# A change to a kernel

A Trainium2 kernel in raw Bass. Each change is traced through the code before it is run; then its result is given, and at the end why.

## The inputs

From the reference program:

~~~python
kernel_name = 'mk_prb_d2_jaxref_r8_7fa0b8'
~~~

The reference program's inputs, by name, type and shape:

~~~text
L0_attn_x: float32 [8, 512, 128]
L0_attn_Wk: float32 [128, 128]
L0_attn_Wq: float32 [128, 128]
L0_attn_Wv: float32 [128, 128]
L0_attn_Wo: float32 [128, 128]
L0_attn_bo: float32 [128]
L0_attn_kln_w: float32 [8]
L0_attn_kln_b: float32 [8]
L0_attn_qln_w: float32 [8]
L0_attn_qln_b: float32 [8]
L0_ffn_norm_gamma: float32 [128]
L0_ffn_slot_norm_gamma: float32 [128]
L0_ffn_slot_embeds: float32 [8, 64, 128]
L0_ffn_w1: float32 [8, 128, 512]
L0_ffn_b1: float32 [8, 512]
L0_ffn_w2: float32 [8, 512, 128]
L0_ffn_b2: float32 [8, 128]
L1_attn_w_q12: float32 [128, 256]
L1_attn_w_k12: float32 [128, 256]
L1_attn_w_v: float32 [128, 128]
L1_attn_lambda_q1: float32 [128]
L1_attn_lambda_k1: float32 [128]
L1_attn_lambda_q2: float32 [128]
L1_attn_lambda_k2: float32 [128]
L1_ffn_ln1_weight: float32 [128]
L1_ffn_ln1_bias: float32 [128]
L1_ffn_ln2_weight: float32 [128]
L1_ffn_ln2_bias: float32 [128]
L1_ffn_qkv_weight: float32 [256, 128]
L1_ffn_proj_weight: float32 [128, 128]
L1_ffn_router_weight: float32 [128, 8]
L1_ffn_moe_w1: float32 [8, 128, 512]
L1_ffn_moe_w2: float32 [8, 512, 128]
~~~

## The kernel

This version passes the check below. Parts that the changes do not touch are left out, as marked.

~~~python
from contextlib import ExitStack
import concourse.bass as bass
from concourse import mybir
ALU = mybir.AluOpType
ACT = mybir.ActivationFunctionType
F32 = mybir.dt.float32
F32R = mybir.dt.float32r
BF16 = mybir.dt.bfloat16
I32 = mybir.dt.int32
X = mybir.AxisListType.X
P = 128
B, T, D = 8, 512, 128
NT = T // P
TILES = B * NT
H, HD = 16, 8
# ... lines 16 to 29 left out
        self.eng, self.sem, self.start, self.n, self.it, self.per = eng, sem, 0, 0, 0, 0
# ... lines 31 to 35 left out
    def link(self, ins):
        self.n += 1
        ins.then_inc(self.sem, 1)
        self.eng.wait_ge(self.sem, self.it * self.per + (self.start + self.n))
def at(half, par, per, n):
    return half * (2 * per) + (par * per + n)
G = 4
NG = H // G
PART_AT = ((slice(0, 3), slice(3, 6, 2), 4), (slice(2, 5), slice(1, 6, 4), 0))
MAX_AT = 6 * HD
SL = 32
QL = 64
class Rounds:
    def __init__(self, times, ahead, period, length, streams):
        items, self.early, self.period = [], set(), period
        for time, item in times:
# ... lines 52 to 55 left out
        self.order = [item for _, item in sorted(items)]
        self.streams = {name: [x for x in self.order if belongs(x)] for name, belongs in streams.items()}
    def place(self, stream, it, item):
# ... lines 59 to 63 left out
        item = (kind, g % self.period, i)
# ... lines 65 to 68 left out
    def place_before(self, stream, item, step, first, last=False):
# ... lines 70 to 78 left out
    def value(self, stream, it, item, earlier):
        length = len(self.streams[stream])
        n = self.streams[stream].index(item) + 1 if earlier else self.place(stream, it, item)
        return it * length + ((1 if earlier else 2) * length + n)
class Skip:
    def __init__(self, rounds, eng, sem, stream, times=1):
        self.eng, self.sem, self.names, self.times = eng, sem, rounds.streams[stream], times
        self.early = rounds.early
        self.past(-len(self.names))
    def past(self, given):
# ... lines 89 to 91 left out
        if n > given:
            if given > 0:
                self.eng.wait_ge(self.sem, self.times * (len(self.names) + given))
            self.eng.sem_inc(self.sem, self.times * (n - given))
    def after(self, item):
        self.past(self.names.index(item) + 1)
AHEAD = 16.5
PG = 2 * NG
# ... lines 100 to 104 left out
def item_times():
    for g in range(PG):
        for kind, times in OF_GROUP.items():
            for i, time in enumerate(times):
                yield 8 * g + time, (kind, g, i)
        if g % NG == NG - 1:
            for kind, time in OF_LAST_GROUP.items():
                yield 8 * g + time, (kind, g, 0)
    for b in range(PG // NG):
        for kind, times in OF_BATCH.items():
            for n, time in enumerate(times):
                yield 8 * NG * b + time, (kind, b, n)
B_ROUNDS = Rounds(item_times(), AHEAD, PG, 8 * PG, {
    "q": lambda x: x[0] == "q", "k": lambda x: x[0] == "k", "unit": lambda x: x[0] in "qk",
    "m": lambda x: x[0] == "m", "pv": lambda x: x[0] == "pv", "ot": lambda x: x[0] == "pv" and x[2] == NT - 1,
    "rows": lambda x: x[0] == "q" and x[2] == 7, "misc": lambda x: x[0] in "KQZOAW",
# ... lines 121 to 126 stand in the diff
    for b in range(2):
        t0 = 8 * b
        yield t0 - 4.0, ("g", b, 0)
# ... lines 130 to 136 left out
C_ROUNDS = Rounds(c_item_times(), 3.45, 2, 16, {
# ... lines 138 to 198 left out
class Plan:
    def __init__(self, times, streams):
        times = list(times)
        self.order = [item for _, item in sorted(times)]
        self.act_order = [item for _, item in sorted((time + EXP_LATER * (item[0] == "s"), item) for time, item in times)]
        self.streams = {name: [x for x in self.order if x[0] in kinds] for name, kinds in streams.items()}
# ... lines 205 to 218 left out
G_ROUNDS = Rounds(g_item_times(), 0, 2, 12, {
    "t": lambda x: x[0] == "t", "h": lambda x: x[0] == "h", "y": lambda x: x[0] == "y"})
def build(nc, x_in, wqkv_in, wo_in, bo_in, qlnw_in, qlnb_in, klnw_in, klnb_in, gam_in, sgam_in, slots_in,
# ... lines 222 to 224 left out
    with ctx:
        def sb(name, shape, dt=F32, at=None):
            return (at or ctx).enter_context(nc.sbuf_tensor(name, shape, dt))
        def sem(name):
            return ctx.enter_context(nc.semaphore(name))
        pair01 = [ctx.enter_context(nc.psum_tensor(f"banks{i}", [P, 2, 512], F32)) for i in range(4)]
        bank = [pair01[i // 2][:, i % 2, :] for i in range(8)]
# ... lines 232 to 268 left out
        C = lambda name, shape, dt=F32: sb("C_" + name, shape, dt, at=memC)
# ... lines 270 to 288 left out
        csum, crs = C("csum", [P, TILES + 2 * NT]), C("crs", [P, TILES])
        eo = C("eo", [P, B, 4, D])
        cst = C("cst", [P, 2, 4, T])
# ... lines 292 to 296 left out
        C_tp, C_ta, C_td = sem("C_turned_in_psum"), sem("C_turned_act"), sem("C_turned_dve")
        C_lg, C_mx, C_ex, C_sc = sem("C_logits"), sem("C_max"), sem("C_exp"), sem("C_scaled")
        C_sp, C_ss2 = sem("C_slots_psum"), sem("C_slots_sbuf")
# ... lines 300 to 303 left out
        C_pp, C_ps = sem("C_pair_psum"), sem("C_pair_sbuf")
        C_st, C_op, C_os = [sem("C_staged_even"), sem("C_staged_odd")], sem("C_out_psum"), sem("C_out_sbuf")
# ... lines 306 to 313 left out
        ln8 = Bm("ln8", [P, 4, HD])
        n1 = Bm("n1", [P, NT, D])
        qs, ks = Bm("qs", [P, 2, NT, H * QL], BF16), Bm("ks", [P, 2, NT, H * QL], BF16)
        vp = Bm("vp", [P, 2, NT, H * SL])
        kp = Bm("kp", [P, NG, 2, 2, T], BF16)
        kt_ = Bm("kt", [P, 2, 2, T], BF16)
        qt1, qt2 = Bm("qt1", [P, 2, 2, T], BF16), Bm("qt2", [P, 2, 2, T], BF16)
        mneg = Bm("mneg", [P, 2, NT, G])
        pt = Bm("pt", [P, G, NT * (NT + 1) // 2 * P])
        ot = Bm("ot", [P, 2, T])
# ... lines 324 to 330 stand in the diff
        B_s1, B_mx, B_m = sem("B_scores_q"), sem("B_max"), sem("B_max_in_q")
        B_s2, B_ex = sem("B_scores_k"), sem("B_exp")
        B_md, B_pv, B_ot = sem("B_masked"), sem("B_pv"), sem("B_o_in_sbuf")
        B_end = sem("B_over")
        memB.close()
        comb_dram = nc.dram_tensor("comb_dram", (B, P, 4 * T), F32, kind="Internal").ap()
        memQ.close()
        memD = ctx.enter_context(ExitStack())
        Dm = lambda name, shape, dt=F32, at=memD: sb("D_" + name, shape, dt, at=at)
# ... lines 340 to 430 left out
        def _(sp):
# ... lines 432 to 435 left out
            sp.dma_start(bo[:], bo_in.partition_broadcast(P)).then_inc(s_w, 16)
            sp.dma_start(b1[:], b1_in).then_inc(s_w, 16)
            sp.dma_start(b2[:], b2_in).then_inc(s_w, 16)
            def expert_weights(pr, par):
                sp.dma_start(w1[:, par, :], w1_in[bass.ds(pr * (2 * P) + par * P, P), :]).then_inc(C_w[par], 16)
# ... lines 441 to 444 left out
            with sp.Fori(0, B // 2) as hb:
                for par in range(2):
                    sp.wait_ge(C_ta, C_ROUNDS.passed("ta", hb, False, "u", par, 3))
                    sp.dma_start(comb_dram[bass.ds(hb * 2 + par, 1)].squeeze(0),
                                 comb[:, par, :, :].rearrange("p m n -> p (m n)")).then_inc(C_cw[par], 16)
            with sp.Fori(1, EXP // 2) as pr:
                for par in range(2):
                    sp.wait_ge(C_ep, at(pr, par, 1, 0))
# ... lines 453 to 470 stand in the diff
                        rows = slice(QL * r, QL * r + QL)
                        sp.dma_start(kp[rows, g % NG, :, r, :], kt_[rows, g % 2]).then_inc(B_kp[g % NG], 16)
# ... lines 473 to 475 left out
            with sp.Fori(0, B // 2 - 1) as it:
# ... lines 477 to 480 left out
            sp.sem_inc(B_end, 1)
# ... lines 482 to 487 left out
            for n in range(4):
                sp.dma_start(lam[:, n, :], lams_in[n, :].partition_broadcast(P)).then_inc(D_in, 16)
# ... lines 490 to 499 left out
            def load_weights(pr, par):
                sp.dma_start(gw1[:, par, :], mw1_in[bass.ds(pr * (2 * P) + par * P, P), :]).then_inc(G_w[par], 16)
# ... lines 502 to 511 left out
            sp.sem_inc(G_zf, 2)
            with sp.Fori(1, EXP // 2) as pr:
                for par in range(2):
                    sp.wait_ge(G_tp, G_ROUNDS.passed("t", pr - 1, False, "t", par, 2))
                    sp.wait_ge(G_id, at(pr, par, 1, 0) - 1)
# ... lines 517 to 520 left out
                    sp.sem_inc(G_zf, 1)
            sp.wait_ge(G_x[0], 16 * (EXP // 2))
            sp.sem_inc(G_x[0], 16)
            sp.wait_ge(G_w[0], 32 * (EXP // 2))
            sp.sem_inc(G_w[0], 32)
            with sp.Fori(0, B) as b:
                sp.wait_ge(G_xr, b + 1)
                sp.dma_start(out[bass.ds(b * T, T), :].rearrange("(i p) d -> p i d", p=P),
                             x[:, bass.ds(b * NT, NT), :]).then_inc(s_out, 16)
            sp.wait_ge(s_out, 16 * B)
        @block.gpsimd
        def _(pool):
# ... lines 533 to 540 left out
                            pattern=[[-1, P]], channel_multiplier=1).then_inc(s_const, 1)
            for n in range(TILES):
                pool.wait_ge(A_qs, n + 1)
# ... lines 544 to 550 stand in the diff
            own.link(g.tensor_copy(identb[:], ident[:]))
            own.link(g.memset(mask_q[:], 0.0))
            own.link(g.affine_select(out=mask_q[:], in_=mask_q[:], compare_op=ALU.is_ge, fill=NEG, base=0,
                                     pattern=[[-1, P]], channel_multiplier=1))
            g.memset(qs[:], 0.0)
# ... lines 556 to 563 stand in the diff
                own.link(g.tensor_scalar(lnw[:, n].rearrange("p (h c) -> p h c", c=HD), ln8[:, n:n + 1, :].broadcast_to([P, H, HD]),
                                         float(HD) ** -0.5 if n == 0 else 1.0, 0.0, ALU.mult, ALU.add))
                own.link(g.tensor_scalar(lnb[:, n].rearrange("p (h c) -> p h c", c=HD), ln8[:, 2 + n:3 + n, :].broadcast_to([P, H, HD]),
                                         float(HD) ** -0.5 if n == 0 else 1.0, 0.0, ALU.mult, ALU.add))
            pool.wait_ge(B_const, 1)
            def pool_round(it, first, last=False):
                skips = Skip(B_ROUNDS, pool, B_md, "m") if first else None
                def masked(item):
                    _, g_, kt = item
                    pool.wait_ge(B_ex, B_ROUNDS.passed("k", it, item in EARLY, "k", g_, 2 * kt + 1))
                    pool.sem_inc(turns, 1)
# ... lines 575 to 577 left out
                def normed(item, n, padded, ready):
                    _, b, step = item
                    ahead = item in EARLY
                    i0 = (it + ahead) * (2 * NT) + b * NT
                    dst = padded[:, b].rearrange("p t (h s) -> p (t h) s", s=QL)
                    if step == 0:
                        pool.wait_ge(B_mf, B_ROUNDS.passed("misc", it, ahead, "KZ"[1 - n], NG * b + NG - 1 - PG, 0))
                        pool.sem_inc(turns, 1)
# ... lines 586 to 591 left out
                    elif step < 3:
                        pool.sem_inc(turns, 1)
                        own.link(g.tensor_tensor(n1[:], n1[:], (lnw, lnb)[step - 1][:, n].unsqueeze(1)
                                                 .broadcast_to([P, NT, D]), (ALU.mult, ALU.add)[step - 1]))
                    else:
                        pool.sem_inc(turns, 1)
                        flat = n1[:].rearrange("p t (h c) -> p (t h) c", c=HD)
                        parts = dst[:, :, 0:6 * HD].rearrange("p h (a c) -> p h a c", c=HD)
                        if step == 3 or step == 5:
                            at_ = PART_AT[n][(step - 3) // 2]
                            own.link(g.tensor_copy(parts[:, :, at_], flat.unsqueeze(2).broadcast_to(
                                [P, NT * H, len(range(6)[at_]), HD])))
                        elif step == 4:
                            own.link(g.tensor_tensor(flat, flat, parts[:, :, 2], ALU.subtract))
# ... lines 606 to 616 stand in the diff
                            skips.after(item)
                    elif kind == "nk":
                        normed(item, 1, ks, B_ks)
                    elif kind == "nq":
                        normed(item, 0, qs, B_qs)
                    elif kind == "nv":
                        pool.wait_ge(B_pv, B_ROUNDS.passed("pv", it, ahead, "pv", NG * b + NG - 1 - PG, NT - 1))
                        pool.sem_inc(turns, 1)
                        i0 = (it + ahead) * (2 * NT) + b * NT
                        for t in range(NT):
                            ins = g.tensor_copy(vp[:, b, t, :].rearrange("p (h s) -> p h s", s=SL)[:, :, 0:HD],
# ... lines 628 to 630 left out
                    else:
                        if first:
                            pool.wait_ge(C_os, NT * (b + 1) + 4)
                        xb = x[:, bass.ds((it + ahead) * (2 * NT) + b * NT, NT), :]
                        g.tensor_tensor(xb, xb, bo[:].unsqueeze(1).broadcast_to([P, NT, D]), ALU.add).then_inc(B_bo, 1)
# ... lines 636 to 641 left out
            pool.sem_inc(B_end, 1)
# ... lines 643 to 648 left out
            g.tensor_scalar(wqk[:, 0:2 * D], wqk[:, 0:2 * D], DSCALE, 0.0, ALU.mult, ALU.add).then_inc(D_wq, 1)
# ... lines 650 to 659 left out
            def group_products(k, n):
# ... lines 661 to 671 left out
                g.tensor_tensor(prod[:, off:off + w].rearrange("p (t g c) -> p t g c", t=s_ + 1, g=2),
                                qv.broadcast_to([P, s_ + 1, 2, 64]), kv.broadcast_to([P, s_ + 1, 2, 64]),
                                ALU.mult).then_inc(D_ps, 1)
# ... lines 675 to 678 left out
            def group_values(k, n):
# ... lines 680 to 688 left out
                for gg in range(2):
                    g.tensor_tensor(
# ... lines 691 to 693 left out
                        vv.rearrange("p s j (k c) -> p (j k) c s", c=HD), ALU.mult).then_inc(D_pv, 1)
# ... lines 695 to 745 left out
        def _(dve):
# ... lines 747 to 807 left out
            def dve_round_c(it, first):
                skips = {"g": Skip(C_ROUNDS, dve, C_xg, "g"), "l": Skip(C_ROUNDS, dve, C_mx, "l"),
                         "c": Skip(C_ROUNDS, dve, C_sc, "c"), "u": Skip(C_ROUNDS, dve, C_td, "td")} if first else None
                for item in C_ROUNDS.order:
                    kind, b, u = item
                    ahead = item in C_ROUNDS.early
                    if first and not ahead:
                        continue
                    def wait(sem_, stream, *what):
                        dve.wait_ge(sem_, C_ROUNDS.passed(stream, it, ahead, *what))
                    if kind == "g":
# ... lines 819 to 826 left out
                        dve.sem_inc(C_xg, 1)
# ... lines 828 to 836 left out
                    elif kind == "u" and u >= 4:
# ... lines 838 to 840 left out
                        v.tensor_copy(disp[:, :, (u - 4) * P:(u - 3) * P],
                                      bank[C_TURN_BANKS[C_ROUNDS.streams["turn"].index(item) % 3]][:].rearrange(
                                          "p (t n) -> p t n", t=NT)).then_inc(C_td, 1)
# ... lines 844 to 852 left out
            v.reciprocal(crs[:], csum[:, 0:TILES]).then_inc(C_crs, 1)
            v.reciprocal(rst8[:], rst8[:]).then_inc(A_done, 1)
            dve.wait_ge(s_w, 16 * 4)
            dve.sem_inc(C_pp, 2)
            with dve.Fori(0, EXP // 2) as pr:
                for par in range(2):
                    dve.wait_ge(C_ep, at(pr, par, 1, 1) + 1)
                    if par == 0:
                        dve.wait_ge(C_pp, pr * 2 + 2)
                    v.tensor_scalar(pair[:, :, par * SLOTS:(par + 1) * SLOTS],
# ... lines 863 to 876 stand in the diff
                    _, g, i = item
                    qt, hp = divmod(i, 2)
                    dve.wait_ge(B_s1, B_ROUNDS.passed("q", it, item in EARLY, "q", g, i))
                    v.tensor_reduce(mneg[:, g % 2, qt, 2 * hp:2 * hp + 2], banks2[pair_of_banks(item)][:, :, 0:(qt + 1) * P],
                                    X, ALU.max, negate=True).then_inc(B_mx, 1)
                def max_rows(item):
                    _, g, i = item
                    dve.wait_ge(B_mx, B_ROUNDS.passed("q", it, item in EARLY, "q", g, i))
# ... lines 885 to 888 left out
                def normalise(g):
                    dve.wait_ge(B_mf, B_ROUNDS.passed("misc", it, False, "O", g, 0))
                    o = bank[6][:].rearrange("p (t h s) -> p t h s", t=NT, h=G)
                    own.link(v.reciprocal(orc[:], o[:, :, :, HD]))
                    if g % NG == 0:
                        dve.wait_ge(B_mf, B_ROUNDS.passed("misc", it, False, "A", g - 1, 0))
# ... lines 895 to 898 left out
                    dve.sem_inc(B_me, 1)
                def residual(g):
                    dve.wait_ge(B_mf, B_ROUNDS.passed("misc", it, False, "W", g, 0))
                    dve.wait_ge(B_bo, at(it, g // NG, 1, 1))
                    xb = x[:, bass.ds(it * (2 * NT) + (g // NG) * NT, NT), :].rearrange("p t d -> p (t d)")
                    own.link(v.tensor_tensor(xb, bank[6][:], xb, ALU.add))
                    dve.sem_inc(B_me, 1)
                    i0 = it * (2 * NT) + (g // NG) * NT
                    for t in range(NT):
                        ins = v.bn_stats(bn6[:, t, :], x[:, bass.ds(i0 + t, 1), :].squeeze(1))
                    own.link(ins)
                    dve.sem_inc(turns, 1)
                    for t in range(NT):
# ... lines 912 to 922 stand in the diff
                        if i == 7:
                            max_rows(item)
# ... lines 925 to 931 left out
            with dve.Fori(0, B // 2 - 1) as it:
# ... lines 933 to 936 left out
            dve.sem_inc(B_end, 1)
# ... lines 938 to 942 left out
            v.tensor_tensor(var2[:], var2[:], st[:, 0:TILES, 1], ALU.mult).then_inc(D_var, 1)
# ... lines 944 to 947 left out
            def norm_rows(q):
# ... lines 949 to 952 left out
                if q >= 2:
                    dve.wait_ge(D_mf, D_PLAN.nth("misc", "L", q - 2, 0))
# ... lines 955 to 972 left out
            def difference(b, t):
# ... lines 974 to 980 left out
                v.scalar_tensor_tensor(out=pr_[:, u, :], in0=pr_[:, u + 1, :], scalar=dco[:, t % 2:t % 2 + 1],
                                       in1=pr_[:, u, :], op0=ALU.mult, op1=ALU.add).then_inc(D_df, 1)
            def outputs(b):
                dve.wait_ge(D_wf, D_PLAN.nth("w", "w", b, NT - 1))
                v.tensor_tensor(od[:, b * NT:(b + 1) * NT, :], bank[0][:].rearrange("p (t d) -> p t d", d=D),
                                dinv[:, b % 2, :, 0:1].broadcast_to([P, NT, D]), ALU.mult).then_inc(D_oe, 1)
            def group_scores(k, n):
# ... lines 988 to 993 left out
                v.tensor_reduce(sc[:, par, n, :, 0:s_ + 1].rearrange("p h t -> p t h"),
                                prod[:, off:off + (s_ + 1) * P].rearrange("p (t h c) -> p t h c", h=H, c=HD),
                                X, ALU.add).then_inc(D_sr, 1)
# ... lines 997 to 1003 left out
            def group_outputs(k, n):
# ... lines 1005 to 1007 left out
                v.tensor_reduce(gun[:, n, :], prodv[:, off:off + (s_ + 1) * P].rearrange("p (c t) -> p c t", c=P),
                                X, ALU.add).then_inc(D_gr, 1)
# ... lines 1010 to 1048 left out
            def choose(hq):
                h, tiles = hq % 2, slice(hq * 2 * NT, (hq + 1) * 2 * NT)
# ... lines 1051 to 1060 left out
            def place_rows(hq):
                h, tiles = hq % 2, slice(hq * 2 * NT, (hq + 1) * 2 * NT)
# ... lines 1063 to 1126 left out
            def dve_round_g(it, first):
                skips = {"t": Skip(G_ROUNDS, dve, G_ts, "t"), "y": Skip(G_ROUNDS, dve, G_ys, "y")} if first else None
                for item in G_ROUNDS.order:
# ... lines 1130 to 1132 left out
                    ahead = item in G_ROUNDS.early
# ... lines 1134 to 1163 left out
            with dve.Fori(0, B // 2) as hb:
                own.loop(hb, 2 * 2)
                for par in range(2):
                    dve.wait_ge(G_bk[par], hb * 32 + 32)
                    for k in range(2):
                        for t in range(NT):
                            i = hb * (2 * NT) + (par * NT + t)
                            xi = x[:, bass.ds(i, 1), :].squeeze(1)
# ... lines 1172 to 1174 left out
                    dve.sem_inc(G_bu, 1)
                    dve.sem_inc(G_xr, 1)
            own.end_loop(B // 2)
        @block.scalar
        def _(act):
# ... lines 1180 to 1182 left out
            act.dma_start(gam[:], gam_in.partition_broadcast(P)).then_inc(C_in, 16)
            act.dma_start(sgam[:], sgam_in.partition_broadcast(P)).then_inc(C_in, 16)
            act.dma_start(se[:], slots_in.rearrange("(i p) d -> p i d", p=P)).then_inc(C_in, 16)
            act.wait_ge(s_const, 2)
            def turned(pair):
# ... lines 1188 to 1218 left out
            a.activation(rst8[:], rst8[:], ACT.Sqrt, bias=eps[:, 0:1], scale=1.0 / HD).then_inc(A_sd, 1)
            for par in range(2):
                act.sem_inc(C_cw[par], 16)
            def act_round_c(it, first):
                skips = {"l": Skip(C_ROUNDS, act, C_ex, "l"), "s": Skip(C_ROUNDS, act, C_ss2, "s"),
                         "ta": Skip(C_ROUNDS, act, C_ta, "ta")} if first else None
                for item in C_ROUNDS.order:
                    kind, b, u = item
                    ahead = item in C_ROUNDS.early
                    if kind in "gc" or (kind == "u" and u >= 4) or (first and not ahead):
                        continue
                    def wait(sem_, stream, *what):
                        act.wait_ge(sem_, C_ROUNDS.passed(stream, it, ahead, *what))
                    if kind in "xu":
                        wait(C_tp, "turn", kind, b, u)
                        src = bank[C_TURN_BANKS[C_ROUNDS.streams["turn"].index(item) % 3]][:]
                        if kind == "x":
                            a.copy(xgT[:, b, :], src).then_inc(C_ta, 1)
                        else:
                            if u == 0:
                                act.wait_ge(C_cw[b], it * 16 + 16 * (1 + ahead))
                            a.copy(comb[:, b, :, u * P:(u + 1) * P], src.rearrange("p (m n) -> p m n", m=4)
                                   ).then_inc(C_ta, 1)
                    elif kind == "l":
                        wait(C_mx, "l", "l", b, u)
                        wait(C_tp, "turn", "u", b - (u < 4), (u - 4) % 8)
                        acc = csum[:, bass.ds((it + ahead) * (2 * NT) + b * NT + u, 1)] if u < 4 else esum[:, u % 4:u % 4 + 1]
                        a.activation(ec[:, u % 4, :], bank[2 + u % 4][:], ACT.Exp, bias=nmax[:, u % 4:u % 4 + 1],
                                     accum_out=acc).then_inc(C_ex, 1)
                    else:
                        wait(C_sp, "s", "s", b, 0)
                        a.copy(slotsT[:, bass.ds(it * 2 + b, 1), :].squeeze(1), bank[6][:]).then_inc(C_ss2, 1)
                    if first:
                        skips["ta" if kind in "xu" else kind].after(item)
# ... lines 1253 to 1258 stand in the diff
                for par in range(2):
                    act.wait_ge(C_ep, at(pr, par, 1, 1))
                    for j in range(NJ):
                        act.wait_ge(C_hp, at(pr, par, NJ, j + 1))
                        a.activation(hT[:, j, :], bank[j][:], ACT.Gelu,
                                     bias=b1[:, bass.ds(pr * (2 * NJ) + (par * NJ + j), 1)]).then_inc(C_hs, 1)
                for q in range(2):
                    act.wait_ge(C_pp, pr * 2 + (q + 1) + 2)
# ... lines 1267 to 1274 stand in the diff
                    kind, g, _ = item
                    act.wait_ge(B_mf, B_ROUNDS.passed("misc", it, item in EARLY, kind, g, 0))
                    if kind == "K":
                        act.wait_ge(B_kp[(g - 2) % NG], 32 * B_ROUNDS.passed(f"K{(g - 2) % NG}", it, item in EARLY, "K", g - 2, 0))
                    a.copy(dst, bank[6][:] if kind == "A" else bank[6][:].bitcast(BF16)).then_inc(B_me, 1)
                def expo(item):
                    _, g, i = item
                    kt, hp = divmod(i, 2)
                    act.wait_ge(B_s2, B_ROUNDS.passed("k", it, item in EARLY, "k", g, i))
                    act.wait_ge(B_pv, B_ROUNDS.passed("pv", it, item in EARLY, "pv", g - 1, kt))
                    w = T - kt * P
                    a.activation(pt[:, 2 * hp:2 * hp + 2, PT_AT[kt]:PT_AT[kt] + w], banks2[pair_of_banks(item)][:, :, 0:w],
                                 ACT.Exp).then_inc(B_ex, 1)
                def out_T(item):
# ... lines 1289 to 1299 stand in the diff
                    elif kind == "pv" and i == NT - 1:
                        out_T(item)
                        if first:
                            skips["ot"].after(item)
                    elif kind in ("K", "Q", "Z", "A"):
                        turned(item, {"K": kt_[:, g % 2].rearrange("p a t -> p (a t)"), "Q": qt1[:, g % 2].rearrange("p a t -> p (a t)"),
# ... lines 1306 to 1312 stand in the diff
            act_round(B // 2 - 1, False, True)
            act.sem_inc(B_end, 1)
            act.wait_ge(B_end, 5)
# ... lines 1316 to 1320 left out
            def turned(item):
                kind, a_, m = item
                n = D_PLAN.nth("misc", *item)
                src = misc_bank(n)
                act.wait_ge(D_mf, n)
                if kind == "L":
                    if a_ >= 2:
                        act.wait_ge(D_mf, D_PLAN.nth("misc", "Q", a_ - 2, 1))
# ... lines 1329 to 1338 left out
                elif kind == "A":
                    if a_ >= 2:
                        act.wait_ge(D_mf, D_PLAN.nth("misc", "H", a_ - 2, 0))
                    ins = a.copy(aoT[:, a_ % 2, :], src)
                else:
                    if a_ >= 2:
                        act.wait_ge(D_mf, D_PLAN.nth("misc", "R", a_ // 2 - 1, 0))
# ... lines 1346 to 1379 left out
            for item in D_PLAN.act_order:
# ... lines 1381 to 1392 left out
                elif kind == "ge":
                    act.wait_ge(D_sub, a_ + 1)
                    a.activation(gex[:, a_ % 2], sc[:, a_ % 2], ACT.Exp, scale=float(HD) ** -0.5).then_inc(D_se, 1)
# ... lines 1396 to 1431 left out
        def _(pe):
            t_ = nc.tensor
# ... lines 1434 to 1464 left out
            def pe_round_c(it, first):
                skips = {"turn": Skip(C_ROUNDS, pe, C_tp, "turn"), "l": Skip(C_ROUNDS, pe, C_lg, "l"),
                         "s": Skip(C_ROUNDS, pe, C_sp, "s")} if first else None
                for item in C_ROUNDS.order:
                    kind, b, u = item
                    ahead = item in C_ROUNDS.early
                    if kind in "gc" or (first and not ahead):
                        continue
                    def wait(sem_, stream, *what):
                        pe.wait_ge(sem_, C_ROUNDS.passed(stream, it, ahead, *what))
                    if kind in "xu":
                        before, earlier = C_ROUNDS.place_before("turn", item, 3, first)
                        if before:
                            by_act = before in C_ROUNDS.streams["ta"]
                            pe.wait_ge(C_ta if by_act else C_td,
# ... lines 1480 to 1493 left out
                    elif kind == "l":
                        before, earlier = C_ROUNDS.place_before("l", item, 4, first)
                        if before:
                            pe.wait_ge(C_ex, C_ROUNDS.value("l", it, before, earlier))
                        if u == 0:
                            wait(C_ta, "ta", "x", b, 0)
                        k = (u % 4) * P
                        left, right = (xgT[:, b, k:k + P], snT[:]) if u < 4 else (snT[:, k:k + P], xgT[:, b, :])
                        t_.matmul(bank[2 + u % 4][:], left, right, start=True, stop=True).then_inc(C_lg, 1)
                    else:
                        wait(C_td, "td", "u", b, 7)
                        wait(C_ss2, "s", "s", b - 1, 0)
# ... lines 1506 to 1513 left out
            pe.wait_ge(C_ss2, 2 * (B // 2 + 2))
            pe.wait_ge(C_ex, 16 * (B // 2 + 2))
            pe.wait_ge(C_ta, 10 * (B // 2 + 2))
            pe.sem_inc(C_hs, 4)
            pe.sem_inc(C_es, 2)
            pe.sem_inc(C_ps, 2)
            with pe.Fori(0, EXP // 2) as pr:
                for par in range(2):
                    e = pr * (2 * SLOTS) + par * SLOTS
                    pe.wait_ge(C_w[par], pr * 32 + 32)
                    for j in range(NJ):
                        pe.wait_ge(C_hs, at(pr, par, NJ, j + 1))
                        t_.matmul(bank[j][:], w1[:, par, j * P:(j + 1) * P], slotsT[:, :, bass.ds(e, SLOTS)],
                                  start=True, stop=True).then_inc(C_hp, 1)
                    pe.wait_ge(C_es, at(pr, par, 1, 1))
                    for j in range(NJ):
                        pe.wait_ge(C_hs, at(pr, par, NJ, j + 1) + 4)
                        ins = t_.matmul(bank[4 + par][:], w2[:, par, j, :], hT[:, j, :], start=(j == 0),
# ... lines 1532 to 1534 left out
                for bb in range(B):
                    if bb % 4 == 0:
                        pe.wait_ge(C_ps, pr * 2 + (bb // 4 + 1))
                    ins = t_.transpose(bank[6 + bb // 4][:, (bb % 4) * P:(bb % 4 + 1) * P], pair[:, bb, :], ident[:])
                    if bb % 4 == 3:
                        ins.then_inc(C_pp, 1)
            skips = {n: Skip(B_ROUNDS, pe, s_, n) for n, s_ in (("q", B_s1), ("k", B_s2), ("pv", B_pv), ("misc", B_mf))}
# ... lines 1542 to 1557 stand in the diff
                def free_banks(item):
                    before, earlier = B_ROUNDS.place_before("unit", item, 3, first, last)
                    if before:
                        pe.wait_ge(B_mx if before[0] == "q" else B_ex,
                                   B_ROUNDS.value(before[0], it, before, earlier))
                    return pair_of_banks(item)
                def scores_q(item):
                    _, g, i = item
                    qt, hp = divmod(i, 2)
                    ring = free_banks(item)
                    if i == 0:
                        pe.wait_ge(B_me, B_ROUNDS.passed("misc", it, item in EARLY, "Q", g, 0))
                        pe.wait_ge(B_kp[g % NG], 32 * B_ROUNDS.passed(f"K{g % NG}", it, item in EARLY, "K", g, 0))
                    for h in range(2):
                        dst = banks2[ring][:, h, 0:(qt + 1) * P]
                        t_.matmul(dst, qt1[:, g % 2, hp, qt * P:(qt + 1) * P], kp[:, g % NG, hp, h, 0:(qt + 1) * P],
# ... lines 1574 to 1577 left out
                def scores_k(item):
                    _, g, i = item
                    kt, hp = divmod(i, 2)
                    ring = free_banks(item)
                    if i == 0:
                        pe.wait_ge(B_me, B_ROUNDS.passed("misc", it, item in EARLY, "Z", g, 0))
# ... lines 1584 to 1588 left out
                def weigh_values(item):
                    _, g, kt = item
                    pe.wait_ge(B_md, B_ROUNDS.passed("m", it, item in EARLY, "m", g, kt))
                    if kt == 0:
                        if g % NG == 0:
                            pe.wait_ge(B_v, batches(item))
                        pe.wait_ge(B_ot, B_ROUNDS.passed("ot", it, item in EARLY, "pv", g - 1, NT - 1))
                    for r in range(G):
                        h = G * (g % NG) + r
                        ins = t_.matmul(bank[7][SL * r:SL * r + SL, kt * P:T],
                                        vp[:, g // NG, kt, SL * h:SL * h + SL],
                                        pt[:, r, PT_AT[kt]:PT_AT[kt] + T - kt * P], start=(kt == 0), stop=(kt == NT - 1))
                    ins.then_inc(B_pv, 1)
                def through_bank_6(item):
                    kind, g, _ = item
                    before, earlier = B_ROUNDS.place_before("misc", item, 1, first, last)
                    if before:
                        pe.wait_ge(B_me, B_ROUNDS.value("misc", it, before, earlier))
                    if kind in "KQZ":
                        if kind == "Z":
                            pe.wait_ge(B_m, B_ROUNDS.passed("rows", it, item in EARLY, "q", g, 7))
                        elif g % NG == 0:
                            pe.wait_ge(B_ks if kind == "K" else B_qs, batches(item))
                        src, halves = ks if kind == "K" else qs, bank[6][:].bitcast(BF16)
                        for hp in range(2):
                            c0 = ((g % NG) * 2 + hp) * P
                            for t in range(NT):
                                k = (hp * NT + t) * P
                                ins = t_.transpose(halves[:, k:k + P], src[:, g // NG, t, c0:c0 + P], identb[:])
                        ins.then_inc(B_mf, 1)
                        return
                    if kind == "O":
                        pe.wait_ge(B_ot, B_ROUNDS.passed("ot", it, item in EARLY, "pv", g, NT - 1))
# ... lines 1622 to 1624 left out
                    for t in range(NT):
                        dst = bank[6][:, t * P:(t + 1) * P]
                        if kind == "W":
                            ins = t_.matmul(dst, aT[:, t * P:(t + 1) * P], wo[:], start=True, stop=True)
# ... lines 1629 to 1639 stand in the diff
                    elif kind == "k":
                        scores_k(item)
                    elif kind == "pv":
# ... lines 1643 to 1645 left out
                    if first:
                        skips["misc" if kind in "KQZOAW" else kind].after(item)
            pe.wait_ge(B_const, 1)
# ... lines 1649 to 1652 left out
            pe.sem_inc(B_end, 1)
# ... lines 1654 to 1710 left out
            def scores(b, u):
# ... lines 1712 to 1748 left out
            def pe_round_g(it, first):
# ... lines 1750 to 1753 left out
                for item in G_ROUNDS.order:
                    kind, e, c = item
                    ahead = item in G_ROUNDS.early
# ... lines 1757 to 1760 left out
                    if kind == "t":
                        if c == 0:
                            pe.wait_ge(G_x[e], it * 16 + 16 * (1 + ahead))
                        before, earlier = G_ROUNDS.place_before("t", item, 2, first)
# ... lines 1765 to 1832 left out
~~~

## The check

Each version is built for the chip and then run in the instruction-level simulator with its race detector on. The run must end, and the outputs must be finite and agree with the reference within bounds. A version can fail by a data race, a semaphore race, a deadlock, NaN or inf, wrong values, a read of memory that it has not written, or a refusal by the build. The simulator fills memory that was never written with NaN and refuses most reads of bytes that still belong to an earlier tile.

## Change 1, to the kernel above

~~~diff
--- before.py
+++ after.py
@@ -121,6 +121,16 @@
     "K0": lambda x: x[0] == "K" and x[1] % NG == 0, "K1": lambda x: x[0] == "K" and x[1] % NG == 1,
     "K2": lambda x: x[0] == "K" and x[1] % NG == 2, "K3": lambda x: x[0] == "K" and x[1] % NG == 3})
 EARLY = B_ROUNDS.early
+OUT_FROM, OUT_STEP = -8.6, 0.61
+def first_round():
+    times = [(time, item) for time, item in item_times() if time < AHEAD]
+    times += [(OUT_FROM + OUT_STEP * n, ("out", n // NT, n % NT)) for n in range(TILES)]
+    return [item for _, item in sorted(times)]
+FIRST_ROUND = first_round()
+def b_items(first, last):
+    if first:
+        return FIRST_ROUND
+    return [item for item in B_ROUNDS.order if not (last and item in EARLY)]
 def pair_of_banks(unit):
     return B_ROUNDS.streams["unit"].index(unit) % 3
 def c_item_times():
@@ -324,7 +334,7 @@
         orc = Bm("orc", [P, NT, G])
         atok = Bm("atok", [P, NT, D])
         aT = Bm("aT", [P, T])
-        B_in, B_const = sem("B_ln_in"), sem("B_constants")
+        B_in, B_const, B_kz = sem("B_ln_in"), sem("B_constants"), sem("B_kp_zero")
         B_ks, B_qs, B_v, B_bo = sem("B_k_split"), sem("B_q_split"), sem("B_v_padded"), sem("B_bo_added")
         B_mf, B_me = sem("B_misc_full"), sem("B_misc_empty")
         B_kp = [sem(f"B_kp{i}") for i in range(NG)]
@@ -453,18 +463,20 @@
                     expert_weights(pr, par)
             for par in range(2):
                 sp.wait_ge(C_cw[par], 16 * (B // 2) + 16)
-            sp.sem_inc(C_op, 2 * NT)
-            with sp.Fori(0, B // 2) as hb:
-                for par in range(2):
-                    sp.wait_ge(C_op, at(hb, par, NT, NT))
-                    sp.dma_start(cst[:, par, :, :].rearrange("p m n -> p (m n)"),
-                                 comb_dram[bass.ds(hb * 2 + par, 1)].squeeze(0)).then_inc(C_st[par], 16)
-            sp.wait_ge(B_const, 1)
+            def stage_comb(b):
+                if b >= 2:
+                    sp.wait_ge(C_op, NT * (b - 1))
+                sp.dma_start(cst[:, b % 2, :, :].rearrange("p m n -> p (m n)"), comb_dram[b]).then_inc(C_st[b % 2], 16)
+            for b in range(2):
+                stage_comb(b)
+            sp.wait_ge(B_kz, 1)
             def spread_keys(it, first, last=False):
                 skips = [Skip(B_ROUNDS, sp, B_kp[g], f"K{g}", 32) for g in range(NG)] if first else None
-                for item in B_ROUNDS.streams["misc"]:
-                    kind, g, _ = item
-                    if kind != "K" or (first and item not in EARLY) or (last and item in EARLY):
+                for item in b_items(first, last):
+                    kind, g, n = item
+                    if kind == "out" and n == NT - 1 and g + 2 < B:
+                        stage_comb(g + 2)
+                    if kind != "K":
                         continue
                     sp.wait_ge(B_me, B_ROUNDS.passed("misc", it, item in EARLY, kind, g, 0))
                     for r in range(2):
@@ -544,7 +556,9 @@
                 if n >= 4:
                     pool.wait_ge(A_ss, n - 3)
                 g.tensor_tensor(sqA[:, n % 4, :], qkv[:, n, 0:2 * D], qkv[:, n, 0:2 * D], ALU.mult).then_inc(A_sq, 1)
-            pool.wait_ge(C_ps, 8 + 2)
+            pool.wait_ge(C_ss2, 2 * (B // 2 + 2))
+            pool.wait_ge(C_ta, 10 * (B // 2 + 2))
+            pool.wait_ge(C_td, 8 * (B // 2 + 2))
             pool.wait_ge(s_w, 16 * 4)
             for par in range(2):
                 pool.wait_ge(C_cw[par], 16 * (B // 2) + 16)
@@ -556,8 +570,7 @@
             own.link(g.memset(ks[:], 0.0))
             own.link(g.memset(vp[:], 0.0))
             g.memset(ks[:].rearrange("p a t (h s) -> p (a t h) s", s=QL)[:, :, MAX_AT:MAX_AT + 2], 1.0)
-            own.link(g.memset(vp[:].rearrange("p a t (h s) -> p (a t h) s", s=SL)[:, :, HD:HD + 1], 1.0))
-            g.memset(kp[:], 0.0).then_inc(B_const, 1)
+            g.memset(vp[:].rearrange("p a t (h s) -> p (a t h) s", s=SL)[:, :, HD:HD + 1], 1.0).then_inc(B_const, 1)
             pool.wait_ge(B_in, 16 * 4)
             pool.wait_ge(A_done, 1)
             for n in range(2):
@@ -606,11 +619,14 @@
                         else:
                             g.tensor_tensor(parts[:, :, PART_AT[n][2]], flat, parts[:, :, 5], ALU.subtract).then_inc(ready, 1)
                             pool.wait_ge(ready, it * 2 + (2 * ahead + b + 1))
-                for item in B_ROUNDS.order:
+                for item in b_items(first, last):
                     kind, b, n = item
                     ahead = item in EARLY
-                    if kind not in ("m", "nk", "nq", "nv", "nb") or (first and not ahead) or (last and ahead):
+                    if kind not in ("m", "nk", "nq", "nv", "nb"):
                         continue
+                    if first and kind == "nb":
+                        pool.wait_ge(C_ps, 8 + 2)
+                        g.memset(kp[:], 0.0).then_inc(B_kz, 1)
                     if kind == "m":
                         masked(item)
                         if first:
@@ -863,14 +879,11 @@
                                     bank[4 + par][:].rearrange("p (b s) -> p b s", b=B),
                                     b2[:, bass.ds(pr * 2 + par, 1)], None, ALU.add).then_inc(C_es, 1)
             dve.wait_ge(C_crs, 1)
-            with dve.Fori(0, B // 2) as hb:
-                for par in range(2):
-                    for t in range(NT):
-                        i = hb * (2 * NT) + (par * NT + t)
-                        xi = x[:, bass.ds(i, 1), :].squeeze(1)
-                        dve.wait_ge(C_op, at(hb, par, NT, t + 1) + 2 * NT)
-                        v.scalar_tensor_tensor(out=xi, in0=bank[t][:, 0:D], scalar=crs[:, bass.ds(i, 1)], in1=xi,
-                                               op0=ALU.mult, op1=ALU.add).then_inc(C_os, 1)
+            def add_experts(b, t):
+                i = b * NT + t
+                dve.wait_ge(C_op, i + 1)
+                v.scalar_tensor_tensor(out=x[:, i, :], in0=bank[7][:, t * P:(t + 1) * P], scalar=crs[:, i:i + 1], in1=x[:, i, :],
+                                       op0=ALU.mult, op1=ALU.add).then_inc(C_os, 1)
             def dve_round(it, first, last=False):
                 skips = {"q": Skip(B_ROUNDS, dve, B_mx, "q"), "rows": Skip(B_ROUNDS, dve, B_m, "rows")} if first else None
                 def max_q(item):
@@ -912,11 +925,11 @@
                         ins = v.bn_aggr(mv[:, t, :], bn6[:, t, :])
                     own.link(ins)
                     own.link(v.tensor_copy(st[:, bass.ds(i0, NT), :], mv[:]))
-                for item in B_ROUNDS.order:
+                for item in b_items(first, last):
                     kind, g, i = item
-                    if (first and item not in EARLY) or (last and item in EARLY):
-                        continue
-                    if kind == "q":
+                    if kind == "out":
+                        add_experts(g, i)
+                    elif kind == "q":
                         max_q(item)
                         if first:
                             skips["q"].after(item)
@@ -1253,6 +1266,8 @@
             act_round_c(-1, True)
             with act.Fori(0, B // 2) as it:
                 act_round_c(it, False)
+            for n, w in enumerate((qlnw_in, klnw_in, qlnb_in, klnb_in)):
+                act.dma_start(ln8[:, n, :], w.partition_broadcast(P)).then_inc(B_in, 16)
             act.wait_ge(s_w, 16 * 4)
             act.sem_inc(C_ep, 1)
             with act.Fori(0, EXP // 2) as pr:
@@ -1267,8 +1282,6 @@
                     a.copy(eo[:, 4 * q:4 * q + 4, bass.ds(pr, 1), :].squeeze(2),
                            bank[6 + q][:].rearrange("p (b d) -> p b d", b=4)).then_inc(C_ps, 1)
             act.wait_ge(C_ps, 8 + 2)
-            for n, w in enumerate((qlnw_in, klnw_in, qlnb_in, klnb_in)):
-                act.dma_start(ln8[:, n, :], w.partition_broadcast(P)).then_inc(B_in, 16)
             def act_round(it, first, last=False):
                 skips = {n: Skip(B_ROUNDS, act, s_, n) for n, s_ in (("k", B_ex), ("ot", B_ot), ("misc", B_me))} if first else None
                 def turned(item, dst):
@@ -1289,11 +1302,11 @@
                     _, g, kt = item
                     act.wait_ge(B_pv, B_ROUNDS.passed("pv", it, item in EARLY, "pv", g, kt))
                     a.copy(ot[:, g % 2, :], bank[7][:]).then_inc(B_ot, 1)
-                for item in B_ROUNDS.order:
+                for item in b_items(first, last):
                     kind, g, i = item
-                    if (first and item not in EARLY) or (last and item in EARLY):
-                        continue
                     if kind == "k":
+                        if first and g == 0 and i == 0:
+                            act.wait_ge(C_os, TILES + 4)
                         expo(item)
                         if first:
                             skips["k"].after(item)
@@ -1306,7 +1319,6 @@
                                       "Z": qt2[:, g % 2].rearrange("p a t -> p (a t)"), "A": aT[:]}[kind])
                         if first:
                             skips["misc"].after(item)
-            act.wait_ge(C_os, TILES + 4)
             act_round(-1, True)
             with act.Fori(0, B // 2 - 1) as it:
                 act_round(it, False)
@@ -1542,16 +1554,14 @@
             pe.wait_ge(C_ps, 8 + 2)
             pe.wait_ge(s_w, 16 * 4)
             pe.sem_inc(C_os, 4)
-            with pe.Fori(0, B // 2) as hb:
-                for par in range(2):
-                    pe.wait_ge(C_st[par], hb * 16 + 16)
-                    for t in range(NT):
-                        pe.wait_ge(C_os, at(hb, par, NT, t + 1))
-                        for m in range(4):
-                            ins = t_.matmul(bank[t][:, 0:D], cst[:, par, m, t * P:(t + 1) * P],
-                                            eo[:, bass.ds(hb * 2 + par, 1), m, :].squeeze(1), start=(m == 0),
-                                            stop=(m == 3))
-                        ins.then_inc(C_op, 1)
+            def sum_experts(b, t):
+                if t == 0:
+                    pe.wait_ge(C_st[b % 2], 16 * (b // 2) + 16)
+                pe.wait_ge(C_os, b * NT + t + 1)
+                for m in range(4):
+                    ins = t_.matmul(bank[7][:, t * P:(t + 1) * P], cst[:, b % 2, m, t * P:(t + 1) * P], eo[:, b, m, :],
+                                    start=(m == 0), stop=(m == 3))
+                ins.then_inc(C_op, 1)
             def pe_round(it, first, last=False):
                 def batches(item):
                     return it * 2 + (2 * (item in EARLY) + item[1] // NG + 1)
@@ -1629,11 +1639,12 @@
                         else:
                             ins = t_.transpose(dst, blocks[t], ident[:])
                     ins.then_inc(B_mf, 1)
-                for item in B_ROUNDS.order:
+                for item in b_items(first, last):
                     kind, g, i = item
-                    if (first and item not in EARLY) or (last and item in EARLY):
+                    if kind in ("m", "nk", "nq", "nv", "nb"):
                         continue
-                    if kind in ("m", "nk", "nq", "nv", "nb"):
+                    if kind == "out":
+                        sum_experts(g, i)
                         continue
                     if kind == "q":
                         scores_q(item)
~~~

### Trace

1. Hunks in order.
- `first_round`/`b_items`: new item list for the prologue round, the early items merged with 32 `("out", b, t)` items at times -8.6 + 0.61n.
- New semaphore `B_kz`.
- sp: `C_op` pre-increment and the staging loop removed. `stage_comb(b)` fills `cst[:, b % 2]` and increments `C_st[b % 2]`. `spread_keys` walks `b_items` after `B_kz`.
- pool: the wait on `C_ps` before the memsets becomes waits on `C_ss2`, `C_ta`, `C_td`. `B_const` moves to the `vp` memset. The `kp` memset moves to the first-round `nb` item and increments `B_kz`.
- dve: the loop over banks 0-3 becomes `add_experts`, reading a slice of `bank[7]`.
- act: `ln8` loads move earlier; the wait on `C_os` moves to the first `expo`.
- pe: the loop becomes `sum_experts`, writing slices of `bank[7]`, waiting `C_st` and `C_os`, incrementing `C_op`.

2. Item order. The old prologue skipped items not in `EARLY`; the new one takes `time < AHEAD`. The constructor of `Rounds` is left out, so equality of the two sets cannot be read. The last out item has time -8.6 + 0.61*31 = 10.31, below 16.5. Each of sp, dve and pe handles "out". Pool and act filter by kind and have no branch for it, so nothing is issued there.

3. `C_st` and `cst`. Batches 0 and 1 are staged unconditionally: `C_st[0]` = 16 and `C_st[1]` = 16. For b=0 pe waits 16*(0//2)+16 = 16; for b=2, 32; for b=7, 16*3+16 = 64. Four stages per parity give 64. Can the stage of batch 2 overwrite `cst[:, 0]` while batch 0 is read? `sp.wait_ge(C_op, NT * (b - 1))` asks for 4, which counts the completed sums of tiles 0-3. For b=7 it asks for 24, tiles through batch 5. This reuse is ordered. Two DMAs on one parity are never in flight together, since the later stage waits for sums that themselves waited for the earlier DMA.

4. `C_op` starts at 0 now that the `2 * NT` increment has gone. dve waits `i + 1`: 1 for the first, 17 for tile 16, 32 for the last. The matching `+ 2 * NT` has gone from dve as well, so the counts agree. Each increment comes from the last of four accumulating matmuls.

5. `C_os` starts at 4 by `pe.sem_inc(C_os, 4)`. pe waits `b * NT + t + 1`. Tile 0 asks 1, tile 1 asks 2, tile 2 asks 3, tile 3 asks 4: all four are met before dve has read anything. Tile 4 asks 5, meaning tile 0 has been read. Tile 17 asks 18, meaning 14 reads are done, through tile 13. Tile 31 asks 32, 28 reads done. So pe can run up to four tiles ahead of dve. The bytes of a slice are protected: tile i overwrites the columns of tile i-4 only after its read.

6. Is byte protection enough now? Before, tile t went to `bank[t][:, 0:D]`, four different banks. Now every tile goes to `bank[7][:, t * P:(t + 1) * P]`. `bank` is `[P, 512]` fp32, 2 KiB a partition, so all four slices lie in one bank, and both sides use all 128 partitions, hence all quadrants. After tile 0, `C_op` = 1 releases dve, which reads `bank[7][:, 0:128]`. At the same time pe may start tile 1, since it asks only `C_os` >= 2 and the value is 4. It writes `bank[7][:, 128:256]`. Nothing orders that write with that read. The Trainium skill's PSUM page says a TensorE write and a VectorE access in one bank and quadrant collide at disjoint columns too, and asks for guarding by bank rather than address.

7. Could other items between out items separate them? At 0.61 time units a tile some other pe work may lie between, but no semaphore from dve's read of tile 0 reaches pe before tile 1. An intervening misc or q item waits on `B_me`, `B_mx` or `B_kp`, and a q item's wait on a dve max could by chance order an earlier read in dve's queue. The ring of three pairs lets units begin with no such wait, and before the first q there is no dve item to wait on. Outs begin at -8.6, and the first K, Q and q items depend on `B_kz`. So at least tiles 0 and 1 are unordered.

8. Accumulation in the shared bank: `start=(m == 0)` clears bits over the whole bank, but pe closes each group of four before the next begins. Earlier slices keep their data, so values themselves are sound.

9. Bank 7 against others. `C_ps` >= 10 precedes all sums, closing act's last reads of bank 7. `weigh_values` writes bank 7 after `B_md`, which follows `B_ex`, and the first `expo` waits `C_os` >= 36, that is 32 reads plus 4. The first pv write is therefore after all out reads. If pe met a pv, or a unit needing an early `expo`, before out tile 31, it would deadlock; the times in `OF_GROUP` are left out, so that stays open.

10. sp waits `B_kz` before `stage_comb(2)`. Pool gives it at the first `nb`, after `C_ps` >= 10. An m item before `nb` would wait on `expo`, hence on all tiles and on batch 2's stage: a cycle. `OF_BATCH` is left out. If two `nb` items were early, the `kp` memset would repeat; batch 1 is offset by 32, so this would take an `nb` time below -15.5.

11. Waits on x: pool's `nb` for b=0 asks `C_os` >= 8, four reads done, so x tiles 0-3 have been updated. The `act` wait moved off the front lets `turned` write `kt_` and `qt1` while `eo` and `cst` live; the layout of `memB` and `memC` is left out. The same gap covers the earlier `ln8` loads and `qs`, `ks`, `vp` memsets. `B_const` still follows the `qs` and `ks` memsets in pool's order, and pe's keys wait on `B_kp`, behind `B_kz`.

12. Weighing: the printed lines show one definite fault, pe filling one slice of bank 7 while dve reads another, admitted by the four-deep `C_os` credit. It arises at the first two tiles. The possible cycles and overlaps rest on hidden lines and rank below it. The forecast is a PSUM bank conflict between the matmuls of `sum_experts` and the read in `add_experts`; the remaining doubt is whether disjoint columns are reported.

Verdict before the run: it fails with a data race (chance of passing: 27 in 100).

### Result

The version failed with a data race.

~~~text
PsumBankConflict: PSUM bank conflict (core 0): DVE READ(banks3) and the earlier PE WRITE(banks3) both use PSUM bank 7, partitions 0-31, and nothing orders them: the earlier instruction is PE instruction #586 and engine DVE is only synchronized with PE instructions through #577.
Prior Instruction I-7253 :  PE Matmult wait:S[C_out_sbuf]>=4 out=[dt.float32@banks3_set+896:[[1024, 128], [1, 128]]] in=[dt.float32@C_eo_set:[[4096, 128], [1, 128]], dt.float32@C_cst_set+384:[[4096, 128], [1, 128]]] start_tensor_calc=True stop_tensor_calc=False tile_size=(128, 128) tile_position=(0, 0) 
Current Instruction I-2302 : DVE TensorScalarPtr wait:S[C_out_psum]>=1 out=[dt.float32@x_set:[[5120, 128], [1, 128]]] in=[dt.float32@banks3_set+512:[[1024, 128], [1, 128]], dt.float32@C_crs_set:[[32, 128], [1, 1]], dt.float32@x_set:[[5120, 128], [1, 128]]] op0=AluOpType.mult reverse0=False op1=AluOpType.add reverse1=False apply_transpose=False is_tensor_scalar_addr=False is_scalar_tensor_tensor=True is_tensor_tensor_scan=False negate_second_output=False  update:S[C_out_sbuf]++1
~~~

## Trying a fix

Step 6 found it. PE #586 waits `C_out_sbuf` >= 4, so it is tile 3 at `banks3_set+896`, while the DVE read at `+512` is tile 0, with `C_out_psum` >= 1. Only the wait in `sum_experts` can require the preceding read without shifting the other `C_os` thresholds.

~~~diff
--- before.py
+++ after.py
@@ -1558,5 +1558,5 @@
                 if t == 0:
                     pe.wait_ge(C_st[b % 2], 16 * (b // 2) + 16)
-                pe.wait_ge(C_os, b * NT + t + 1)
+                pe.wait_ge(C_os, b * NT + t + 4)
                 for m in range(4):
                     ins = t_.matmul(bank[7][:, t * P:(t + 1) * P], cst[:, b % 2, m, t * P:(t + 1) * P], eo[:, b, m, :],
~~~

Tile i now asks `i + 4`: four initial counts plus all i earlier reads. Tile 0 passes at 4 and tile 31 asks 35 of the final 36, so the counts can be met. Both engines walk the same item list, and the stricter wait only points back to an earlier item, so it should add no cycle. The remaining doubt is the hidden memory layout and the early item times, which could hold a second fault. Chance of passing: 77 in 100.

The patched version passed the check.

The run confirms that the wait cures the fault: every new tile in bank 7 follows the previous tile's read, with bank and items unchanged. It was not run on a chip. PE gives up running sums ahead of the DVE reads. "Only the wait in `sum_experts`" is too strong: a wait before `sum_experts(g, i)` in the item loop would do the same. The forecast's doubts about hidden lines did not materialise in this check.

## Why change 1 failed

The Trainium skill's PSUM page decides the case: bank and quadrant are guarded whole, disjoint columns included. Before the change the same credit was safe because tile t used `bank[t]`, so a bank was written again only after its read. By that page a chip would be harmed too when the accesses overlap in time: error 1004 and mostly wrong reads (not run).

The trace in hindsight. Steps 5 and 6 decided it. The message happens to name a later write than step 6 does; tile 1's is equally unordered.

Step 7 goes beyond the printed lines in "the first K, Q and q items depend on `B_kz`": in `through_bank_6`, K waits `B_ks` and Q waits `B_qs`, and of these three kinds on pe only q waits `B_kp`, which sp raises after `B_kz`. `act` also waits `B_kp` before it copies a K out of bank 6, which may hold back a later transpose through that bank. Whether the first K or Q follows the `kp` memset rests on left-out lines and times. The finding does not need it.

The result settles step 12's doubt: disjoint columns are reported. The cycles feared in steps 9 and 10 rested on left-out times; the patched version keeps that item order, with a stricter `C_os` wait on pe, and ends, so neither occurs. The overlaps of step 11 rested on a hidden layout; the patched version keeps those moves and none was reported.

To carry over. When outputs that rotated through several PSUM banks are packed into column slices of one bank on the same partitions, recheck every credit-style wait: a count that protects each slice's bytes can still let TensorE write the bank while VectorE or ScalarE reads another slice.
